# A change to a kernel

A Trainium2 kernel in Tile for eight cores. Each change is traced through the code before it is run; then its result is given, and at the end why.

## The inputs

From the reference program:

~~~python
kernel_name = 'mk_adj_resnorm_d2_adj_r2_9e1e99'
~~~

The reference program's inputs, by name, type and shape, before any split over the cores:

~~~text
x: bfloat16 [64, 128, 256]
adj: bfloat16 [64, 128, 128]
L0_gnn_Wv: bfloat16 [256, 256]
L0_gnn_bv: bfloat16 [256]
L0_gnn_aw: bfloat16 [512, 1]
L0_gnn_ab: bfloat16 [1]
L0_gnn_Wk: bfloat16 [3, 256, 256]
L0_gnn_bk: bfloat16 [3, 256]
L1_gnn_Wq_w: bfloat16 [256, 256]
L1_gnn_Wq_b: bfloat16 [256]
L1_gnn_Wk_w: bfloat16 [256, 256]
L1_gnn_Wk_b: bfloat16 [256]
L1_gnn_Wv_w: bfloat16 [256, 256]
L1_gnn_Wv_b: bfloat16 [256]
~~~

## The kernel

This version passes the check below.

~~~python
import concourse.bass as bass
import concourse.tile as tile
from concourse import mybir
from concourse.libnrt import ArmIdentity
from concourse.masks import make_identity
from concourse.kernels.custom_comms.operand import get_peer_info
BF = mybir.dt.bfloat16
F32 = mybir.dt.float32
ALU = mybir.AluOpType
ACTF = mybir.ActivationFunctionType
ENG = mybir.EngineType
NCORE = 8
NODE = 128
G = 2
NP = 4
D = 256
N = 128
BANKS = 8
STAGGER = 3500
def input_shard_spec():
    eight = ("core_a", "core_b", "hbm")
    return {"x": (eight, None, None), "adj": (eight, None, None)}
class Op:
    def __init__(self, name, alts, deps, alloc, free, lag):
        self.name, self.alts, self.deps = name, alts, deps
        self.alloc, self.free, self.lag = alloc, free, lag
        self.users = []
        self.start = self.end = None
class Plan:
    LAT = {"PE": 270, "ACT": 160, "DVE": 160, "POOL": 180, "LOAD": 0}
    def __init__(self):
        self.ops, self.by = [], {}
    def op(self, name, alts, deps=(), alloc=None, free=(), lag=0):
        o = Op(name, alts, [self.by[d] for d in deps], alloc, free, lag)
        for d in o.deps:
            d.users.append(o)
        self.ops.append(o)
        self.by[name] = o
        return o
    def schedule(self, bonus):
        for o in reversed(self.ops):
            dur = min(a[1] for a in o.alts)
            o.cp = dur + max([u.cp + self.LAT[o.alts[0][0]] for u in o.users], default=0)
        prio = {o: o.cp + bonus(o) for o in self.ops}
        free_at = {}
        banks = BANKS
        freeing = []
        pend = {}
        for o in self.ops:
            for b in o.free:
                pend[b] = pend.get(b, 0) + 1
        bank_t = [0] * BANKS
        left = list(self.ops)
        out = []
        while left:
            best = None
            for o in left:
                if any(d.end is None for d in o.deps):
                    continue
                if o.alloc and not bank_t:
                    continue
                ready = max([d.end + self.LAT[d.eng] for d in o.deps], default=0)
                if o.alloc:
                    ready = max(ready, min(bank_t))
                for eng, dur, fn in o.alts:
                    s = max(ready, free_at.get(eng, 0)) if eng != "LOAD" else 0
                    key = (s, -prio[o], s + dur)
                    if best is None or key < best[0]:
                        best = (key, o, eng, dur, fn, s)
            key, o, eng, dur, fn, s = best
            if len(o.alts) > 1:
                ready = max([d.end + self.LAT[d.eng] for d in o.deps], default=0)
                if o.alloc:
                    ready = max(ready, min(bank_t))
                cand = min(
                    (max(ready, free_at.get(a[0], 0)) + a[1], i) for i, a in enumerate(o.alts)
                )
                eng, dur, fn = o.alts[cand[1]]
                s = max(ready, free_at.get(eng, 0))
            o.start, o.end, o.eng, o.fn = s, s + dur, eng, fn
            if eng != "LOAD":
                free_at[eng] = o.end
            if o.alloc:
                bank_t.remove(min(bank_t))
            for b in o.free:
                pend[b] -= 1
                if pend[b] == 0:
                    bank_t.append(o.end + 200)
            left.remove(o)
            out.append(o)
        out.sort(key=lambda o: o.start)
        return out
def kernel(tc: tile.TileContext, ins: dict, outs: list) -> None:
    nc = tc.nc
    out = outs[0]
    x, adj = ins["x"], ins["adj"]
    Wv0, bv0, aw, ab = ins["L0_gnn_Wv"], ins["L0_gnn_bv"], ins["L0_gnn_aw"], ins["L0_gnn_ab"]
    Wk0, bk0 = ins["L0_gnn_Wk"], ins["L0_gnn_bk"]
    Wqw, Wqb = ins["L1_gnn_Wq_w"], ins["L1_gnn_Wq_b"]
    Wkw, Wkb = ins["L1_gnn_Wk_w"], ins["L1_gnn_Wk_b"]
    Wvw, Wvb = ins["L1_gnn_Wv_w"], ins["L1_gnn_Wv_b"]
    mm = nc.tensor.matmul
    tr = nc.tensor.transpose
    act = nc.scalar.activation
    V = nc.vector
    arms = {}
    for k in range(NODE):
        a = ArmIdentity(k, n=NODE)
        arms[a.logical] = a
    with (
        tc.tile_pool(name="keep", bufs=1) as kp,
        tc.tile_pool(name="ps", bufs=BANKS, space=bass.MemoryType.PSUM) as ps,
    ):
        gather = [kp.tile([128, NCORE - 1, G * D], BF, name=f"gather{p}") for p in range(NP)]
        nc.scalar.preload_act_table_set("natural_log_exp_and_others")
        def bank(shape, name, dt=F32):
            return ps.tile(shape, dt, name=name, tag="bank")
        def sb(shape, name, dt=BF):
            return kp.tile(shape, dt, name=name)
        warm = sb([128, 512], "warm")
        V.memset(warm[:], 0.0)
        ident = sb([128, 128], "ident")
        make_identity(nc, ident[:])
        ones = sb([128, 128], "ones")
        V.memset(ones[:], 1.0)
        eps5 = sb([128, 1], "eps5", F32)
        V.memset(eps5[:], 1e-5)
        eps12 = sb([128, 1], "eps12", F32)
        V.memset(eps12[:], 1e-12)
        xall = sb([128, NP * G, D], "xall")
        aall = sb([128, NP * G, N], "aall")
        def load_x(a, b, eng):
            eng.dma_start(out=xall[:, a:b, :], in_=x[a:b].rearrange("g n d -> n g d"))
        def load_adj(a, b, eng):
            eng.dma_start(out=aall[:, a:b, :], in_=adj[a:b].rearrange("g n d -> n g d"))
        def wtile(name, src):
            t = sb([128, 2, 256], name)
            return t, src.rearrange("(c p) o -> p c o", p=128)
        rows = sb([10, 128], "rows")
        ab_bc = sb([128, 1], "ab_bc")
        bk_sb = sb([3, 256], "bk0")
        bvw_bc = sb([128, 256], "bvw_bc")
        wv0_sb, wv0_src = wtile("wv0", Wv0)
        wk0_sb = sb([128, 6, 256], "wk0")
        load_x(0, 2, nc.sync)
        nc.scalar.dma_start(out=wv0_sb[:], in_=wv0_src)
        nc.gpsimd.dma_start(out=rows[0:4, :], in_=aw[:, :].rearrange("(r p) o -> r (p o)", p=128))
        nc.gpsimd.dma_start(out=rows[4:6, :], in_=bv0[:].rearrange("(r p) -> r p", p=128))
        nc.gpsimd.dma_start(out=rows[6:8, :], in_=Wqb[:].rearrange("(r p) -> r p", p=128))
        nc.gpsimd.dma_start(out=rows[8:10, :], in_=Wkb[:].rearrange("(r p) -> r p", p=128))
        nc.gpsimd.dma_start(out=ab_bc[:], in_=ab[:].partition_broadcast(128))
        load_adj(0, 4, nc.sync)
        nc.scalar.dma_start(out=wk0_sb[:], in_=Wk0[:, :, :].rearrange("k (c p) o -> p (k c) o", p=128))
        load_x(2, 4, nc.sync)
        load_x(4, 8, nc.sync)
        nc.gpsimd.dma_start(out=bk_sb[:], in_=bk0[:, :])
        wq_sb, s = wtile("wq", Wqw)
        nc.gpsimd.dma_start(out=wq_sb[:], in_=s)
        wk_sb, s = wtile("wk", Wkw)
        nc.gpsimd.dma_start(out=wk_sb[:], in_=s)
        wvv_sb, s = wtile("wvv", Wvw)
        nc.gpsimd.dma_start(out=wvv_sb[:], in_=s)
        load_adj(4, 8, nc.sync)
        nc.gpsimd.dma_start(out=bvw_bc[:], in_=Wvb[:].partition_broadcast(128))
        xs = [xall[:, G * p : G * p + G, :] for p in range(NP)]
        ads = [aall[:, G * p : G * p + G, :] for p in range(NP)]
        P = Plan()
        t = {}
        pe = lambda cols, fn: [("PE", int(cols / 1.95) + 20, fn)]
        any_bf = lambda n, f: [
            ("DVE", int(65 + n / 1.92), lambda: f(V.tensor_copy)),
            ("ACT", int(51 + n / 1.2), lambda: f(nc.scalar.copy)),
        ]
        any_f32 = lambda n, f: [
            ("ACT", int(51 + n / 1.2), lambda: f(nc.scalar.copy)),
            ("DVE", int(65 + n / 0.96), lambda: f(V.tensor_copy)),
        ]
        def load(name, at):
            o = P.op(name, [("LOAD", at, lambda: None)])
            return o
        load("l_x.0", 2500)
        load("l_rows", 3600)
        load("l_wv0", 2900)
        load("l_a.0", 3300)
        load("l_a.1", 3300)
        load("l_wk0", 4300)
        load("l_x.1", 4700)
        load("l_x.2", 5400)
        load("l_x.3", 5400)
        load("l_wq", 6000)
        load("l_wk", 6400)
        load("l_wvv", 6800)
        load("l_a.2", 7200)
        load("l_a.3", 7200)
        load("l_bvw", 7600)
        def warmup():
            w = bank([128, 512], "wu")
            for _ in range(8):
                mm(w[:], lhsT=warm[:, 0:128], rhs=warm[:], start=True, stop=True)
        P.op("warm", [("PE", 2300, warmup)])
        def f():
            tp = t["wvtp"] = bank([128, 2, 256], "wvtp", BF)
            for o in range(2):
                for m in range(2):
                    tr(tp[:, o, m * 128 : m * 128 + 128], wv0_sb[:, m, o * 128 : o * 128 + 128], ident[:])
            t["rtp"] = bank([128, 10], "rtp", BF)
            tr(t["rtp"][:], rows[:], ident[0:10, 0:10])
        P.op("u_tp", pe(640, f), ["l_wv0", "l_rows"], alloc="utp")
        def f(cp=None):
            t["wv0T"] = sb([128, 2, 256], "wv0T")
            V.tensor_copy(t["wv0T"][:], t["wvtp"][:])
            t["cols"] = sb([128, 10], "cols")
            V.tensor_copy(t["cols"][:], t["rtp"][:])
            t["bv_bc"] = sb([128, 2, 128], "bv_bc")
            V.tensor_copy(t["bv_bc"][:], t["rtp"][:, 4:6].to_broadcast([128, 2, 128]))
        P.op("u_ev", [("DVE", 331 + 70 + 200, f)], ["u_tp"], free=["utp"])
        def f():
            up = t["up"] = bank([128, 6], "up")
            wv0T, cols = t["wv0T"], t["cols"]
            aw_h = [cols[:, 0:4].rearrange("p (h c) -> p c h", h=2)[:, c, :] for c in range(2)]
            for m in range(2):
                for c in range(2):
                    mm(up[:, 2 * m : 2 * m + 2], lhsT=wv0T[:, c, m * 128 : m * 128 + 128], rhs=aw_h[c],
                       start=c == 0, stop=c == 1)
            for c in range(2):
                mm(up[:, 4:6], lhsT=t["bv_bc"][:, c, :], rhs=aw_h[c], start=c == 0, stop=c == 1)
        P.op("u_mm", pe(400, f), ["u_ev"], alloc="ups")
        def f():
            ub = t["u_bc"] = sb([128, 4, 128], "u_bc")
            V.tensor_copy(ub[:], t["up"][:, 0:4].to_broadcast([128, 4, 128]))
            cu = sb([128, 2], "cu", F32)
            V.tensor_copy(cu[:], t["up"][:, 4:6])
            cst = t["cst"] = sb([128, 1], "cst", F32)
            V.scalar_tensor_tensor(out=cst[:], in0=cu[:, 0:1], scalar=cu[:, 1:2], in1=ab_bc[:],
                                   op0=ALU.add, op1=ALU.add)
            cst2 = t["cst02"] = sb([128, 1], "cst02", F32)
            V.tensor_scalar(out=cst2[:], in0=cst[:], scalar1=0.2, scalar2=None, op0=ALU.mult)
        P.op("u", [("DVE", 600 + 70 + 400, f)], ["u_mm"], free=["ups"])
        def f():
            mt = t["mt_ps"] = bank([128, 2, 256], "mt_ps")
            for m in range(2):
                for c in range(2):
                    mm(mt[:, m, :], lhsT=wk_sb[:, c, m * 128 : m * 128 + 128], rhs=wq_sb[:, c, :],
                       start=c == 0, stop=c == 1)
        P.op("mt_mm", pe(1024, f), ["l_wq", "l_wk"], alloc="mtp")
        def f(cp):
            t["mt"] = sb([128, 2, 256], "mt")
            cp(t["mt"][:], t["mt_ps"][:])
        P.op("mt", any_f32(512, f), ["mt_mm"], free=["mtp"])
        def f():
            tp = t["wvvtp"] = bank([128, 2, 2, 128], "wvvtp", BF)
            for c in range(2):
                for o in range(2):
                    tr(tp[:, c, o, :], wvv_sb[:, o, c * 128 : c * 128 + 128], ident[:])
        P.op("wvT_tp", pe(512, f), ["l_wvv"], alloc="wvvp")
        def f(cp):
            t["wvT"] = sb([128, 2, 256], "wvT")
            cp(t["wvT"][:], t["wvvtp"][:].rearrange("p c o n -> p c (o n)"))
        P.op("wvT", any_bf(512, f), ["wvT_tp"], free=["wvvp"])
        def f():
            t["bq_bc"] = sb([128, 2, 128], "bq_bc")
            V.tensor_copy(t["bq_bc"][:], t["cols"][:, 6:8].to_broadcast([128, 2, 128]))
        P.op("bq_bc", [("DVE", 200, f)], ["u_ev"])
        def f():
            gp = t["gp"] = bank([128, 5], "gp")
            cols = t["cols"]
            for m in range(2):
                for c in range(2):
                    mm(gp[:, m : m + 1], lhsT=wq_sb[:, c, m * 128 : m * 128 + 128], rhs=cols[:, 8 + c : 9 + c],
                       start=c == 0, stop=c == 1)
            for m in range(2):
                for c in range(2):
                    mm(gp[:, 2 + m : 3 + m], lhsT=wk_sb[:, c, m * 128 : m * 128 + 128],
                       rhs=cols[:, 6 + c : 7 + c], start=c == 0, stop=c == 1)
            for c in range(2):
                mm(gp[:, 4:5], lhsT=t["bq_bc"][:, c, :], rhs=cols[:, 8 + c : 9 + c], start=c == 0, stop=c == 1)
        P.op("gv_mm", pe(600, f), ["bq_bc", "l_wq", "l_wk"], alloc="gvp")
        def f():
            gv = t["gv"] = sb([128, 5], "gv", F32)
            V.tensor_copy(gv[:], t["gp"][:])
            cv = t["cv_bc"] = sb([128, 2, 128], "cv_bc")
            V.tensor_copy(cv[:], t["gp"][:, 2:4].to_broadcast([128, 2, 128]))
        P.op("gv", [("DVE", 70 + 330, f)], ["gv_mm"], free=["gvp"])
        def pair(p):
            k = lambda s: f"{s}.{p}"
            T = {}
            t[p] = T
            def S(name, alts, deps=(), alloc=None, free=()):
                glob = lambda d: d if d in P.by else k(d)
                P.op(k(name), alts, [glob(d) for d in deps],
                     alloc=alloc and k(alloc), free=[k(b) for b in free])
            def w(shape, name, dt=BF):
                T[name] = sb(shape, f"{name}_{p}", dt)
                return T[name]
            def f():
                tp = T["xtp"] = bank([128, 2, G, 128], f"xtp_{p}", BF)
                for g in range(G):
                    for c in range(2):
                        tr(tp[:, c, g, :], xs[p][:, g, c * 128 : c * 128 + 128], ident[:])
            S("x_tp", pe(512, f), ["l_x"], alloc="xtp")
            def f(cp):
                cp(w([128, 2, G, 128], "xT")[:], T["xtp"][:])
            S("xT", any_bf(512, f), ["x_tp"], free=["xtp"])
            def f():
                tp = T["atp"] = bank([128, G, 128], f"atp_{p}", BF)
                for g in range(G):
                    tr(tp[:, g, :], ads[p][:, g, :], ident[:])
            S("a_tp", pe(256, f), ["l_a"], alloc="atp")
            def f(cp):
                cp(w([128, G, 128], "adjT")[:], T["atp"][:])
            S("adjT", any_bf(256, f), ["a_tp"], free=["atp"])
            def f():
                z = T["z"] = bank([128, G, 128], f"z_{p}")
                xT, ub = T["xT"], t["u_bc"]
                for c in range(2):
                    mm(z[:], lhsT=ub[:, 2 * c + 1, :], rhs=xT[:, c], start=c == 0, stop=False)
                for g in range(G):
                    for c in range(2):
                        mm(z[:, g, :], lhsT=xT[:, c, g, :], rhs=ub[:, 2 * c, :], start=False,
                           stop=c == 1 and g == G - 1)
            S("z", pe(1024, f), ["xT", "u"], alloc="z")
            def f():
                act(w([128, G, 128], "e1")[:], T["z"][:], ACTF.Exp, bias=t["cst"][:])
            S("e1", [("ACT", 340, f)], ["z"], free=["z"])
            def f():
                act(w([128, G, 128], "e2")[:], T["z"][:], ACTF.Exp, bias=t["cst02"][:], scale=0.2)
            S("e2", [("ACT", 340, f)], ["z"], free=["z"])
            def f():
                V.tensor_tensor(out=w([128, G, 128], "em")[:], in0=T["e1"][:], in1=T["e2"][:], op=ALU.max)
            S("em", [("DVE", 202, f)], ["e1", "e2"])
            def f():
                V.tensor_tensor(out=w([128, G, 128], "al")[:], in0=T["em"][:], in1=T["adjT"][:], op=ALU.mult)
            S("al", [("DVE", 202, f)], ["em", "adjT"])
            def f():
                r = T["rs"] = bank([128, G, 128], f"rs_{p}")
                mm(r[:], lhsT=ones[:], rhs=T["al"][:], start=True, stop=True)
            S("rs", pe(256, f), ["al"], alloc="rs")
            def f():
                act(w([128, G, 128], "lrs", F32)[:], T["rs"][:], ACTF.Ln, bias=eps12[:])
            S("lrs", [("ACT", 340, f)], ["rs"], free=["rs"])
            def f():
                act(w([128, G, 128], "ri")[:], T["lrs"][:], ACTF.Exp, scale=-1.0)
            S("ri", [("ACT", 310, f)], ["lrs"])
            def f():
                V.tensor_tensor(out=w([128, G, 128], "TT")[:], in0=T["al"][:], in1=T["ri"][:], op=ALU.mult)
            S("TT", [("DVE", 202, f)], ["al", "ri"])
            def f():
                p2 = T["p2"] = bank([128, G, 256], f"p2_{p}")
                for g in range(G):
                    for c in range(2):
                        mm(p2[:, g, :], lhsT=T["xT"][:, c, g, :], rhs=wk0_sb[:, 4 + c, :],
                           start=c == 0, stop=c == 1)
            S("p2", pe(1024, f), ["xT", "l_wk0"], alloc="p2")
            def f(cp):
                cp(w([128, G, 256], "p2s")[:], T["p2"][:])
            S("p2s", any_f32(512, f), ["p2"], free=["p2"])
            def f():
                v = T["v"] = bank([128, G, 256], f"v_{p}")
                for g in range(G):
                    for c in range(2):
                        mm(v[:, g, :], lhsT=T["xT"][:, c, g, :], rhs=wk0_sb[:, 2 + c, :], start=c == 0, stop=False)
                    mm(v[:, g, :], lhsT=T["TT"][:, g, :], rhs=T["p2s"][:, g, :], start=False, stop=True)
            S("v", pe(1536, f), ["p2s", "TT"], alloc="v")
            def f(cp):
                cp(w([128, G, 256], "vs")[:], T["v"][:])
            S("vs", any_f32(512, f), ["v"], free=["v"])
            def f():
                h = T["h"] = bank([128, G, 256], f"h_{p}")
                for g in range(G):
                    mm(h[:, g, :], lhsT=ones[0:3, :], rhs=bk_sb[:], start=True, stop=False)
                    for c in range(2):
                        mm(h[:, g, :], lhsT=T["xT"][:, c, g, :], rhs=wk0_sb[:, c, :], start=False, stop=False)
                    mm(h[:, g, :], lhsT=T["TT"][:, g, :], rhs=T["vs"][:, g, :], start=False, stop=True)
            S("h", pe(2048, f), ["vs"], alloc="h")
            def f():
                V.scalar_tensor_tensor(out=w([128, G, 256], "y")[:], in0=T["h"][:], scalar=0.0, in1=xs[p][:],
                                       op0=ALU.max, op1=ALU.add)
            S("y", [("DVE", 602, f)], ["h"], free=["h"])
            def norm(src, pre, dst, choices):
                def f():
                    mv = w([128, G, 2], pre + "mv", F32)
                    bs = [w([128, 6], f"{pre}bs{g}", F32) for g in range(G)]
                    for g in range(G):
                        V.bn_stats(bs[g][:], T[src][:, g, :])
                    for g in range(G):
                        V.bn_aggr(mv[:, g, :], bs[g][:])
                S(pre + "st", [("DVE", 860, f)], [src])
                def f():
                    act(w([128, G], pre + "ln", F32)[:], T[pre + "mv"][:, :, 1], ACTF.Ln, bias=eps5[:])
                S(pre + "ln", [("ACT", 190, f)], [pre + "st"])
                def f():
                    act(w([128, G], pre + "rstd", F32)[:], T[pre + "ln"][:], ACTF.Exp, scale=-0.5)
                S(pre + "rstd", [("ACT", 100, f)], [pre + "ln"])
                def ap(eng):
                    def f():
                        d = T[dst] if dst in T else w([128, G, 256], dst)
                        mv, rstd = T[pre + "mv"], T[pre + "rstd"]
                        for g in range(G):
                            eng.tensor_scalar(
                                out=d[:, g, :], in0=T[src][:, g, :], scalar1=mv[:, g, 0:1],
                                scalar2=rstd[:, g : g + 1], op0=ALU.subtract, op1=ALU.mult,
                            )
                    return f
                alts = {"DVE": ("DVE", 512, ap(V)), "POOL": ("POOL", 2380, ap(nc.gpsimd))}
                S(dst, [alts[c] for c in choices], [pre + "rstd"])
            norm("y", "a", "x1", ["DVE"])
            def f():
                tp = T["x1tp"] = bank([128, 2, G, 128], f"x1tp_{p}", BF)
                for g in range(G):
                    for c in range(2):
                        tr(tp[:, c, g, :], T["x1"][:, g, c * 128 : c * 128 + 128], ident[:])
            S("x1_tp", pe(512, f), ["x1"], alloc="x1tp")
            def f(cp):
                cp(w([128, 2, G, 128], "x1T")[:], T["x1tp"][:])
            S("x1T", any_bf(512, f), ["x1_tp"], free=["x1tp"])
            def f():
                b = w([128, G, 256], "x1b")
                for g in range(G):
                    nc.gpsimd.tensor_tensor(out=b[:, g, :], in0=T["x1"][:, g, :], in1=bvw_bc[:], op=ALU.add)
            S("x1b", [("POOL", 1250, f)], ["x1", "l_bvw"])
            def f():
                yt = T["yt"] = bank([128, 2, G, 128], f"yt_{p}")
                for m in range(2):
                    for c in range(2):
                        mm(yt[:, m], lhsT=t["mt"][:, c, m * 128 : m * 128 + 128], rhs=T["x1T"][:, c],
                           start=c == 0, stop=c == 1)
            S("yt", pe(1024, f), ["x1T", "mt"], alloc="yt")
            def f():
                ys = w([128, 2, G, 128], "yts")
                for m in range(2):
                    act(ys[:, m], T["yt"][:, m], ACTF.Identity, bias=t["gv"][:, m : m + 1])
            def f2():
                ys = w([128, 2, G, 128], "yts")
                for m in range(2):
                    V.tensor_scalar(out=ys[:, m], in0=T["yt"][:, m], scalar1=t["gv"][:, m : m + 1],
                                    scalar2=None, op0=ALU.add)
            S("yts", [("ACT", 716, f), ("DVE", 790, f2)], ["yt", "gv"], free=["yt"])
            def f():
                v2 = T["v2"] = bank([128, G, 256], f"v2_{p}")
                for g in range(G):
                    for c in range(2):
                        mm(v2[:, g, :], lhsT=T["x1T"][:, c, g, :], rhs=t["wvT"][:, c, :], start=c == 0, stop=c == 1)
            S("v2", pe(1024, f), ["x1T", "wvT"], alloc="v2")
            def f(cp):
                cp(w([128, G, 256], "v2s")[:], T["v2"][:])
            S("v2s", any_f32(512, f), ["v2"], free=["v2"])
            def f():
                wt = T["w"] = bank([128, G, 130], f"w_{p}")
                for g in range(G):
                    for c in range(2):
                        mm(wt[:, g, 0:128], lhsT=T["x1T"][:, c, g, :], rhs=t["cv_bc"][:, c, :], start=c == 0, stop=False)
                    for c in range(2):
                        mm(wt[:, g, 0:128], lhsT=T["yts"][:, c, g, :], rhs=T["x1T"][:, c, g, :], start=False, stop=c == 1)
            S("w", pe(1024, f), ["yts", "gv"], alloc="w")
            def f():
                act(w([128, G, 128], "ex")[:], T["w"][:, :, 0:128], ACTF.Exp, bias=t["gv"][:, 4:5])
            S("ex", [("ACT", 340, f)], ["w"])
            def f():
                V.tensor_tensor(out=w([128, G, 128], "a2")[:], in0=T["ex"][:], in1=T["adjT"][:], op=ALU.mult)
            S("a2", [("DVE", 202, f)], ["ex"])
            def f():
                o = T["o"] = bank([128, G, 256], f"o_{p}")
                for g in range(G):
                    mm(T["w"][:, g, 128:129], lhsT=T["a2"][:, g, :], rhs=ones[:, 0:1], start=True, stop=True)
                    mm(o[:, g, :], lhsT=T["a2"][:, g, :], rhs=T["v2s"][:, g, :], start=True, stop=True)
            S("o", pe(620, f), ["a2", "v2s"], alloc="o")
            def f():
                V.reciprocal(w([128, G], "r2", F32)[:], T["w"][:, :, 128])
            S("r2", [("DVE", 77, f)], ["o"], free=["w"])
            def f():
                y2 = w([128, G, 256], "y2")
                for g in range(G):
                    V.scalar_tensor_tensor(
                        out=y2[:, g, :], in0=T["o"][:, g, :], scalar=T["r2"][:, g : g + 1], in1=T["x1b"][:, g, :],
                        op0=ALU.mult, op1=ALU.add,
                    )
            S("y2", [("DVE", 792, f)], ["r2", "x1b"], free=["o"])
            norm("y2", "b", "fin", ["DVE", "POOL"])
            S("xch", [("POOL", 700, lambda: exchange(p))], ["fin"])
        for p in range(NP):
            pair(p)
        with tc.collective(
            replica_groups=[list(range(NCORE))], shared_outs=[g[:] for g in gather], sems=NP
        ) as cc:
            def exchange(p):
                fin = t[p]["fin"]
                total = 0
                for r in range(1, NCORE):
                    total += bin(get_peer_info(arms[r].pa, arms[0].pa).peer_dma_mask).count("1")
                for arm in tc.SwitchCoreId([ENG.Pool, ENG.SP], n=NODE):
                    r = arm.logical % NCORE
                    root = arms[arm.logical - r]
                    if r:
                        info = get_peer_info(arm.pa, root.pa)
                        cc.remote_dma(
                            gather[p][:, r - 1, :], fin[:].rearrange("p g d -> p (g d)"),
                            remote_sem=cc.sems[p], pid=info.peer_pid,
                            routing_id=info.peer_routing_id, dma_engine_mask=info.peer_dma_mask,
                        )
                    else:
                        if p == 0:
                            cc.wait_entry_barrier(synchronizes=[gather[p][:]])
                        cc.wait_inc(cc.sems[p], total, acquire=[gather[p][:]])
                        nc.sync.dma_start(
                            out=out[G * p : G * p + G].rearrange("g n d -> n g d"), in_=fin[:]
                        )
                        for g in range(G):
                            nc.sync.dma_start(
                                out=out[:, :, :].rearrange("(r b) n d -> n r b d", r=NCORE)[:, 1:, G * p + g, :],
                                in_=gather[p][:, :, g * D : g * D + D],
                            )
            def bonus(o):
                return STAGGER * (NP - 1 - int(o.name[-1])) if "." in o.name else 20000
            order = P.schedule(bonus)
            with tc.manual_schedule():
                for o in order:
                    o.fn()
~~~

## The check

Each version is built for the chip and then run in the instruction-level simulator with its race detector on. The run must end, and the outputs must be finite and agree with the reference within bounds. A version can fail by a data race, a semaphore race, a deadlock, NaN or inf, wrong values, a read of memory that it has not written, or a refusal by the build. The simulator fills memory that was never written with NaN and refuses most reads of bytes that still belong to an earlier tile. Tile gives a tile its slot at its first write; tiles of one tag take their slots in the order in which the code first writes them, while other ready work may be reordered; a deadlock over slots is found when the kernel is built.

## Change 1, to the kernel above

~~~diff
--- before.py
+++ after.py
@@ -27,7 +27,7 @@
         self.users = []
         self.start = self.end = None
 class Plan:
-    LAT = {"PE": 270, "ACT": 160, "DVE": 160, "POOL": 180, "LOAD": 0}
+    LAT = {"PE": 270, "ACT": 160, "DVE": 160, "POOL": 180, "LOAD": 0, "STORE": 0}
     def __init__(self):
         self.ops, self.by = [], {}
     def op(self, name, alts, deps=(), alloc=None, free=(), lag=0):
@@ -136,31 +136,37 @@
         def wtile(name, src):
             t = sb([128, 2, 256], name)
             return t, src.rearrange("(c p) o -> p c o", p=128)
-        rows = sb([10, 128], "rows")
+        awr = sb([4, 128], "awr")
+        bvr = sb([2, 128], "bvr")
+        bqr = sb([2, 128], "bqr")
+        bkr = sb([2, 128], "bkr")
         ab_bc = sb([128, 1], "ab_bc")
         bk_sb = sb([3, 256], "bk0")
         bvw_bc = sb([128, 256], "bvw_bc")
         wv0_sb, wv0_src = wtile("wv0", Wv0)
         wk0_sb = sb([128, 6, 256], "wk0")
+        wk0_src = Wk0[:, :, :].rearrange("k (c p) o -> p (k c) o", p=128)
+        two = lambda v: v[:].rearrange("(r p) -> r p", p=128)
+        nc.scalar.dma_start(out=wv0_sb[:], in_=wv0_src)
+        nc.sync.dma_start(out=awr[:], in_=aw[:, :].rearrange("(r p) o -> r (p o)", p=128))
         load_x(0, 2, nc.sync)
-        nc.scalar.dma_start(out=wv0_sb[:], in_=wv0_src)
-        nc.gpsimd.dma_start(out=rows[0:4, :], in_=aw[:, :].rearrange("(r p) o -> r (p o)", p=128))
-        nc.gpsimd.dma_start(out=rows[4:6, :], in_=bv0[:].rearrange("(r p) -> r p", p=128))
-        nc.gpsimd.dma_start(out=rows[6:8, :], in_=Wqb[:].rearrange("(r p) -> r p", p=128))
-        nc.gpsimd.dma_start(out=rows[8:10, :], in_=Wkb[:].rearrange("(r p) -> r p", p=128))
+        nc.scalar.dma_start(out=bvr[:], in_=two(bv0))
+        nc.sync.dma_start(out=wk0_sb[:, 4:6, :], in_=wk0_src[:, 4:6, :])
+        load_x(2, 4, nc.sync)
+        nc.sync.dma_start(out=wk0_sb[:, 0:4, :], in_=wk0_src[:, 0:4, :])
+        load_adj(0, 4, nc.sync)
+        load_x(4, 8, nc.sync)
+        load_adj(4, 8, nc.sync)
         nc.gpsimd.dma_start(out=ab_bc[:], in_=ab[:].partition_broadcast(128))
-        load_adj(0, 4, nc.sync)
-        nc.scalar.dma_start(out=wk0_sb[:], in_=Wk0[:, :, :].rearrange("k (c p) o -> p (k c) o", p=128))
-        load_x(2, 4, nc.sync)
-        load_x(4, 8, nc.sync)
         nc.gpsimd.dma_start(out=bk_sb[:], in_=bk0[:, :])
+        nc.gpsimd.dma_start(out=bqr[:], in_=two(Wqb))
+        nc.gpsimd.dma_start(out=bkr[:], in_=two(Wkb))
         wq_sb, s = wtile("wq", Wqw)
         nc.gpsimd.dma_start(out=wq_sb[:], in_=s)
         wk_sb, s = wtile("wk", Wkw)
         nc.gpsimd.dma_start(out=wk_sb[:], in_=s)
         wvv_sb, s = wtile("wvv", Wvw)
         nc.gpsimd.dma_start(out=wvv_sb[:], in_=s)
-        load_adj(4, 8, nc.sync)
         nc.gpsimd.dma_start(out=bvw_bc[:], in_=Wvb[:].partition_broadcast(128))
         xs = [xall[:, G * p : G * p + G, :] for p in range(NP)]
         ads = [aall[:, G * p : G * p + G, :] for p in range(NP)]
@@ -175,67 +181,78 @@
             ("ACT", int(51 + n / 1.2), lambda: f(nc.scalar.copy)),
             ("DVE", int(65 + n / 0.96), lambda: f(V.tensor_copy)),
         ]
+        def dve_pool(f):
+            return [("DVE", 202, lambda: f(V)), ("POOL", 640, lambda: f(nc.gpsimd))]
         def load(name, at):
             o = P.op(name, [("LOAD", at, lambda: None)])
             return o
-        load("l_x.0", 2500)
-        load("l_rows", 3600)
-        load("l_wv0", 2900)
-        load("l_a.0", 3300)
-        load("l_a.1", 3300)
-        load("l_wk0", 4300)
-        load("l_x.1", 4700)
-        load("l_x.2", 5400)
-        load("l_x.3", 5400)
-        load("l_wq", 6000)
-        load("l_wk", 6400)
-        load("l_wvv", 6800)
-        load("l_a.2", 7200)
-        load("l_a.3", 7200)
-        load("l_bvw", 7600)
+        for name, at in (
+            ("l_aw", 2300), ("l_wv0", 3100), ("l_bv", 3500), ("l_x.0", 3500), ("l_w2", 4200), ("l_x.1", 4700),
+            ("l_w10", 5400), ("l_a.0", 6000), ("l_a.1", 6000), ("l_x.2", 6900), ("l_x.3", 6900),
+            ("l_a.2", 7300), ("l_a.3", 7300), ("l_sm", 6000), ("l_wq", 7500), ("l_wk", 7900),
+            ("l_wvv", 8300), ("l_bvw", 8600),
+        ):
+            load(name, at)
+        def fill(n):
+            for _ in range(n):
+                mm(t["wu"][:, 0:256], lhsT=warm[:, 0:128], rhs=warm[:, 0:256], start=True, stop=True)
         def warmup():
-            w = bank([128, 512], "wu")
-            for _ in range(8):
-                mm(w[:], lhsT=warm[:, 0:128], rhs=warm[:], start=True, stop=True)
-        P.op("warm", [("PE", 2300, warmup)])
+            t["wu"] = bank([128, 512], "wu")
+            for _ in range(5):
+                mm(t["wu"][:], lhsT=warm[:, 0:128], rhs=warm[:], start=True, stop=True)
+        P.op("warm", [("PE", 2200, warmup)])
+        def f():
+            t["awp"] = bank([128, 4], "awp", BF)
+            tr(t["awp"][:], awr[:], ident[0:4, 0:4])
+        P.op("aw_tp", pe(64, f), ["l_aw"], alloc="awp")
+        def f(cp):
+            t["awc"] = sb([128, 2, 2], "awc")
+            cp(t["awc"][:], t["awp"][:].rearrange("p (h c) -> p c h", h=2))
+        P.op("awc", any_bf(4, f), ["aw_tp"], free=["awp"])
         def f():
             tp = t["wvtp"] = bank([128, 2, 256], "wvtp", BF)
             for o in range(2):
                 for m in range(2):
                     tr(tp[:, o, m * 128 : m * 128 + 128], wv0_sb[:, m, o * 128 : o * 128 + 128], ident[:])
-            t["rtp"] = bank([128, 10], "rtp", BF)
-            tr(t["rtp"][:], rows[:], ident[0:10, 0:10])
-        P.op("u_tp", pe(640, f), ["l_wv0", "l_rows"], alloc="utp")
-        def f(cp=None):
+        P.op("u_tp", pe(512, f), ["l_wv0"], alloc="utp")
+        def f():
             t["wv0T"] = sb([128, 2, 256], "wv0T")
             V.tensor_copy(t["wv0T"][:], t["wvtp"][:])
-            t["cols"] = sb([128, 10], "cols")
-            V.tensor_copy(t["cols"][:], t["rtp"][:])
-            t["bv_bc"] = sb([128, 2, 128], "bv_bc")
-            V.tensor_copy(t["bv_bc"][:], t["rtp"][:, 4:6].to_broadcast([128, 2, 128]))
-        P.op("u_ev", [("DVE", 331 + 70 + 200, f)], ["u_tp"], free=["utp"])
-        def f():
-            up = t["up"] = bank([128, 6], "up")
-            wv0T, cols = t["wv0T"], t["cols"]
-            aw_h = [cols[:, 0:4].rearrange("p (h c) -> p c h", h=2)[:, c, :] for c in range(2)]
+        P.op("u_ev", [("DVE", 331, f)], ["u_tp"], free=["utp"])
+        def f():
+            up = t["up"] = bank([128, 4], "up")
             for m in range(2):
                 for c in range(2):
-                    mm(up[:, 2 * m : 2 * m + 2], lhsT=wv0T[:, c, m * 128 : m * 128 + 128], rhs=aw_h[c],
-                       start=c == 0, stop=c == 1)
+                    mm(up[:, 2 * m : 2 * m + 2], lhsT=t["wv0T"][:, c, m * 128 : m * 128 + 128],
+                       rhs=t["awc"][:, c, :], start=c == 0, stop=c == 1)
+        P.op("u_mm", pe(250, f), ["u_ev", "awc"], alloc="ups")
+        for h, nm in ((1, "ui"), (0, "uj")):
+            def f(cp, h=h, nm=nm):
+                ub = t[nm] = sb([128, 2, 128], nm)
+                cp(ub[:], t["up"][:].rearrange("p (m h) -> p h m", h=2)[:, h, :].to_broadcast([128, 2, 128]))
+            P.op(nm, any_f32(256, f), ["u_mm"], free=["ups"])
+        def f():
+            t["bvp"] = bank([128, 2], "bvp", BF)
+            tr(t["bvp"][:], bvr[:], ident[0:2, 0:2])
+        P.op("bv_tp", pe(64, f), ["l_bv"], alloc="bvp")
+        def f():
+            t["bv_bc"] = sb([128, 2, 128], "bv_bc")
+            V.tensor_copy(t["bv_bc"][:], t["bvp"][:].to_broadcast([128, 2, 128]))
+        P.op("bv_bc", [("DVE", 330, f)], ["bv_tp"], free=["bvp"])
+        def f():
+            cp = t["cp"] = bank([128, 2], "cp")
             for c in range(2):
-                mm(up[:, 4:6], lhsT=t["bv_bc"][:, c, :], rhs=aw_h[c], start=c == 0, stop=c == 1)
-        P.op("u_mm", pe(400, f), ["u_ev"], alloc="ups")
-        def f():
-            ub = t["u_bc"] = sb([128, 4, 128], "u_bc")
-            V.tensor_copy(ub[:], t["up"][:, 0:4].to_broadcast([128, 4, 128]))
+                mm(cp[:], lhsT=t["bv_bc"][:, c, :], rhs=t["awc"][:, c, :], start=c == 0, stop=c == 1)
+        P.op("c_mm", pe(130, f), ["bv_bc", "awc"], alloc="cp")
+        def f():
             cu = sb([128, 2], "cu", F32)
-            V.tensor_copy(cu[:], t["up"][:, 4:6])
+            V.tensor_copy(cu[:], t["cp"][:])
             cst = t["cst"] = sb([128, 1], "cst", F32)
             V.scalar_tensor_tensor(out=cst[:], in0=cu[:, 0:1], scalar=cu[:, 1:2], in1=ab_bc[:],
                                    op0=ALU.add, op1=ALU.add)
             cst2 = t["cst02"] = sb([128, 1], "cst02", F32)
             V.tensor_scalar(out=cst2[:], in0=cst[:], scalar1=0.2, scalar2=None, op0=ALU.mult)
-        P.op("u", [("DVE", 600 + 70 + 400, f)], ["u_mm"], free=["ups"])
+        P.op("cst", [("DVE", 520, f)], ["c_mm", "l_sm"], free=["cp"])
         def f():
             mt = t["mt_ps"] = bank([128, 2, 256], "mt_ps")
             for m in range(2):
@@ -258,22 +275,29 @@
             cp(t["wvT"][:], t["wvvtp"][:].rearrange("p c o n -> p c (o n)"))
         P.op("wvT", any_bf(512, f), ["wvT_tp"], free=["wvvp"])
         def f():
+            t["qkp"] = bank([128, 4], "qkp", BF)
+            tr(t["qkp"][:, 0:2], bqr[:], ident[0:2, 0:2])
+            tr(t["qkp"][:, 2:4], bkr[:], ident[0:2, 0:2])
+        P.op("qk_tp", pe(128, f), ["l_sm"], alloc="qkp")
+        def f():
+            t["cols"] = sb([128, 4], "cols")
+            V.tensor_copy(t["cols"][:], t["qkp"][:])
             t["bq_bc"] = sb([128, 2, 128], "bq_bc")
-            V.tensor_copy(t["bq_bc"][:], t["cols"][:, 6:8].to_broadcast([128, 2, 128]))
-        P.op("bq_bc", [("DVE", 200, f)], ["u_ev"])
+            V.tensor_copy(t["bq_bc"][:], t["qkp"][:, 0:2].to_broadcast([128, 2, 128]))
+        P.op("bq_bc", [("DVE", 400, f)], ["qk_tp"], free=["qkp"])
         def f():
             gp = t["gp"] = bank([128, 5], "gp")
             cols = t["cols"]
             for m in range(2):
                 for c in range(2):
-                    mm(gp[:, m : m + 1], lhsT=wq_sb[:, c, m * 128 : m * 128 + 128], rhs=cols[:, 8 + c : 9 + c],
+                    mm(gp[:, m : m + 1], lhsT=wq_sb[:, c, m * 128 : m * 128 + 128], rhs=cols[:, 2 + c : 3 + c],
                        start=c == 0, stop=c == 1)
             for m in range(2):
                 for c in range(2):
                     mm(gp[:, 2 + m : 3 + m], lhsT=wk_sb[:, c, m * 128 : m * 128 + 128],
-                       rhs=cols[:, 6 + c : 7 + c], start=c == 0, stop=c == 1)
+                       rhs=cols[:, c : c + 1], start=c == 0, stop=c == 1)
             for c in range(2):
-                mm(gp[:, 4:5], lhsT=t["bq_bc"][:, c, :], rhs=cols[:, 8 + c : 9 + c], start=c == 0, stop=c == 1)
+                mm(gp[:, 4:5], lhsT=t["bq_bc"][:, c, :], rhs=cols[:, 2 + c : 3 + c], start=c == 0, stop=c == 1)
         P.op("gv_mm", pe(600, f), ["bq_bc", "l_wq", "l_wk"], alloc="gvp")
         def f():
             gv = t["gv"] = sb([128, 5], "gv", F32)
@@ -311,46 +335,46 @@
             S("adjT", any_bf(256, f), ["a_tp"], free=["atp"])
             def f():
                 z = T["z"] = bank([128, G, 128], f"z_{p}")
-                xT, ub = T["xT"], t["u_bc"]
+                xT = T["xT"]
                 for c in range(2):
-                    mm(z[:], lhsT=ub[:, 2 * c + 1, :], rhs=xT[:, c], start=c == 0, stop=False)
-                for g in range(G):
-                    for c in range(2):
-                        mm(z[:, g, :], lhsT=xT[:, c, g, :], rhs=ub[:, 2 * c, :], start=False,
+                    mm(z[:], lhsT=t["ui"][:, c, :], rhs=xT[:, c], start=c == 0, stop=False)
+                for g in range(G):
+                    for c in range(2):
+                        mm(z[:, g, :], lhsT=xT[:, c, g, :], rhs=t["uj"][:, c, :], start=False,
                            stop=c == 1 and g == G - 1)
-            S("z", pe(1024, f), ["xT", "u"], alloc="z")
+            S("z", pe(1024, f), ["xT", "ui", "uj"], alloc="z")
             def f():
                 act(w([128, G, 128], "e1")[:], T["z"][:], ACTF.Exp, bias=t["cst"][:])
-            S("e1", [("ACT", 340, f)], ["z"], free=["z"])
+            S("e1", [("ACT", 358, f)], ["z", "cst"], free=["z"])
             def f():
                 act(w([128, G, 128], "e2")[:], T["z"][:], ACTF.Exp, bias=t["cst02"][:], scale=0.2)
-            S("e2", [("ACT", 340, f)], ["z"], free=["z"])
-            def f():
-                V.tensor_tensor(out=w([128, G, 128], "em")[:], in0=T["e1"][:], in1=T["e2"][:], op=ALU.max)
-            S("em", [("DVE", 202, f)], ["e1", "e2"])
-            def f():
-                V.tensor_tensor(out=w([128, G, 128], "al")[:], in0=T["em"][:], in1=T["adjT"][:], op=ALU.mult)
-            S("al", [("DVE", 202, f)], ["em", "adjT"])
+            S("e2", [("ACT", 358, f)], ["z", "cst"], free=["z"])
+            def f(eng):
+                eng.tensor_tensor(out=w([128, G, 128], "em")[:], in0=T["e1"][:], in1=T["e2"][:], op=ALU.max)
+            S("em", dve_pool(f), ["e1", "e2"])
+            def f(eng):
+                eng.tensor_tensor(out=w([128, G, 128], "al")[:], in0=T["em"][:], in1=T["adjT"][:], op=ALU.mult)
+            S("al", dve_pool(f), ["em", "adjT"])
             def f():
                 r = T["rs"] = bank([128, G, 128], f"rs_{p}")
                 mm(r[:], lhsT=ones[:], rhs=T["al"][:], start=True, stop=True)
             S("rs", pe(256, f), ["al"], alloc="rs")
             def f():
                 act(w([128, G, 128], "lrs", F32)[:], T["rs"][:], ACTF.Ln, bias=eps12[:])
-            S("lrs", [("ACT", 340, f)], ["rs"], free=["rs"])
+            S("lrs", [("ACT", 358, f)], ["rs"], free=["rs"])
             def f():
                 act(w([128, G, 128], "ri")[:], T["lrs"][:], ACTF.Exp, scale=-1.0)
             S("ri", [("ACT", 310, f)], ["lrs"])
-            def f():
-                V.tensor_tensor(out=w([128, G, 128], "TT")[:], in0=T["al"][:], in1=T["ri"][:], op=ALU.mult)
-            S("TT", [("DVE", 202, f)], ["al", "ri"])
+            def f(eng):
+                eng.tensor_tensor(out=w([128, G, 128], "TT")[:], in0=T["al"][:], in1=T["ri"][:], op=ALU.mult)
+            S("TT", dve_pool(f), ["al", "ri"])
             def f():
                 p2 = T["p2"] = bank([128, G, 256], f"p2_{p}")
                 for g in range(G):
                     for c in range(2):
                         mm(p2[:, g, :], lhsT=T["xT"][:, c, g, :], rhs=wk0_sb[:, 4 + c, :],
                            start=c == 0, stop=c == 1)
-            S("p2", pe(1024, f), ["xT", "l_wk0"], alloc="p2")
+            S("p2", pe(1024, f), ["xT", "l_w2"], alloc="p2")
             def f(cp):
                 cp(w([128, G, 256], "p2s")[:], T["p2"][:])
             S("p2s", any_f32(512, f), ["p2"], free=["p2"])
@@ -360,7 +384,7 @@
                     for c in range(2):
                         mm(v[:, g, :], lhsT=T["xT"][:, c, g, :], rhs=wk0_sb[:, 2 + c, :], start=c == 0, stop=False)
                     mm(v[:, g, :], lhsT=T["TT"][:, g, :], rhs=T["p2s"][:, g, :], start=False, stop=True)
-            S("v", pe(1536, f), ["p2s", "TT"], alloc="v")
+            S("v", pe(1536, f), ["p2s", "TT", "l_w10"], alloc="v")
             def f(cp):
                 cp(w([128, G, 256], "vs")[:], T["v"][:])
             S("vs", any_f32(512, f), ["v"], free=["v"])
@@ -371,7 +395,7 @@
                     for c in range(2):
                         mm(h[:, g, :], lhsT=T["xT"][:, c, g, :], rhs=wk0_sb[:, c, :], start=False, stop=False)
                     mm(h[:, g, :], lhsT=T["TT"][:, g, :], rhs=T["vs"][:, g, :], start=False, stop=True)
-            S("h", pe(2048, f), ["vs"], alloc="h")
+            S("h", pe(2048, f), ["vs", "l_sm"], alloc="h")
             def f():
                 V.scalar_tensor_tensor(out=w([128, G, 256], "y")[:], in0=T["h"][:], scalar=0.0, in1=xs[p][:],
                                        op0=ALU.max, op1=ALU.add)
@@ -401,9 +425,19 @@
                                 scalar2=rstd[:, g : g + 1], op0=ALU.subtract, op1=ALU.mult,
                             )
                     return f
-                alts = {"DVE": ("DVE", 512, ap(V)), "POOL": ("POOL", 2380, ap(nc.gpsimd))}
+                def on_act():
+                    d = T[dst] if dst in T else w([128, G, 256], dst)
+                    mv, rstd = T[pre + "mv"], T[pre + "rstd"]
+                    nm = w([128, G], pre + "nm", F32)
+                    V.scalar_tensor_tensor(out=nm[:], in0=mv[:, :, 0], scalar=-1.0, in1=rstd[:],
+                                           op0=ALU.mult, op1=ALU.mult)
+                    for g in range(G):
+                        act(d[:, g, :], T[src][:, g, :], ACTF.Identity, bias=nm[:, g : g + 1],
+                            scale=rstd[:, g : g + 1])
+                alts = {"DVE": ("DVE", 512, ap(V)), "POOL": ("POOL", 2380, ap(nc.gpsimd)),
+                        "ACT": ("ACT", 1050, on_act)}
                 S(dst, [alts[c] for c in choices], [pre + "rstd"])
-            norm("y", "a", "x1", ["DVE"])
+            norm("y", "a", "x1", ["DVE", "ACT"])
             def f():
                 tp = T["x1tp"] = bank([128, 2, G, 128], f"x1tp_{p}", BF)
                 for g in range(G):
@@ -454,10 +488,10 @@
             S("w", pe(1024, f), ["yts", "gv"], alloc="w")
             def f():
                 act(w([128, G, 128], "ex")[:], T["w"][:, :, 0:128], ACTF.Exp, bias=t["gv"][:, 4:5])
-            S("ex", [("ACT", 340, f)], ["w"])
-            def f():
-                V.tensor_tensor(out=w([128, G, 128], "a2")[:], in0=T["ex"][:], in1=T["adjT"][:], op=ALU.mult)
-            S("a2", [("DVE", 202, f)], ["ex"])
+            S("ex", [("ACT", 358, f)], ["w"])
+            def f(eng):
+                eng.tensor_tensor(out=w([128, G, 128], "a2")[:], in0=T["ex"][:], in1=T["adjT"][:], op=ALU.mult)
+            S("a2", dve_pool(f), ["ex", "adjT"])
             def f():
                 o = T["o"] = bank([128, G, 256], f"o_{p}")
                 for g in range(G):
@@ -475,8 +509,9 @@
                         op0=ALU.mult, op1=ALU.add,
                     )
             S("y2", [("DVE", 792, f)], ["r2", "x1b"], free=["o"])
-            norm("y2", "b", "fin", ["DVE", "POOL"])
-            S("xch", [("POOL", 700, lambda: exchange(p))], ["fin"])
+            norm("y2", "b", "fin", ["DVE", "POOL", "ACT"])
+            S("xch", [("POOL", 500, lambda: exchange(p))], ["fin"])
+            S("sto", [("STORE", 2912, lambda: None)], ["xch"])
         for p in range(NP):
             pair(p)
         with tc.collective(
@@ -509,9 +544,21 @@
                                 out=out[:, :, :].rearrange("(r b) n d -> n r b d", r=NCORE)[:, 1:, G * p + g, :],
                                 in_=gather[p][:, :, g * D : g * D + D],
                             )
+            def fillers(order):
+                at = 0
+                for o in order:
+                    if o.eng != "PE":
+                        continue
+                    if o.start > 9500:
+                        break
+                    n = int((o.start - at) / 140) if o.name != "warm" else 0
+                    if n > 0:
+                        o.fn = (lambda fn=o.fn, n=min(n, 10): (fill(n), fn()))
+                    at = o.end
             def bonus(o):
                 return STAGGER * (NP - 1 - int(o.name[-1])) if "." in o.name else 20000
             order = P.schedule(bonus)
+            fillers(order)
             with tc.manual_schedule():
                 for o in order:
                     o.fn()
~~~

### Trace

1. Hunks in order.
 - `LAT` gains "STORE".
 - `rows` [10,128] splits into `awr` [4,128] and `bvr`, `bqr`, `bkr` [2,128]. The loads move between queues, and `wk0_sb` is filled by two DMAs, `[:, 4:6, :]` and `[:, 0:4, :]`.
 - `dve_pool` is new and the load names change. `wu` (PSUM, tag "bank") stays reachable through `t["wu"]` for `fill`.
 - The `u` chain splits into `awp`/`awc`, `wvtp`, `up` [128,4], `ui`/`uj`, `bvp`/`bv_bc`, `cp`/`cst`. `cols` shrinks to 4 columns, filled from `qkp`.
 - `z`, `e1`, `e2`, `p2`, `v`, `h`, `a2` get new dependencies. `em`, `al`, `TT`, `a2` may go to Pool.
 - `norm` gains `on_act` with tile `nm`. A `sto` op with no instructions is added.
 - `fillers` wraps PE ops with dummy matmuls.

2. Who writes each new operand? `awr` is filled whole by one DMA, and `tr(t["awp"][:], awr[:], ident[0:4, 0:4])` gives [128,4]. `bvr`, `bqr` and `bkr` are likewise whole [2,128] tiles. `wk0_sb` rows 4:6 and 0:4 together cover 0..5, and `p2` reads 4+c, `v` 2+c, `h` c. In `wk0_src` the merged (k c) index equals 2k+c, so slice 4:6 is k=2. Every byte is written by a DMA traced before its readers, and Tile orders them.

3. Are the new transposes legal? The Trainium skill's PSUM page says a 2-byte transpose writes pairs as 4-byte words, and odd counts or unaligned runs go wrong. The counts here are 4, 2, 2 and 2; the second `qkp` output starts at element 2, byte 4. All pairs are aligned words. A later transpose clears only written-bits, and nothing accumulates in `qkp`. Legal.

4. Is the algebra kept? Before, `u_bc` column 2m+h came from `up[:, 2m:2m+2]`. Now `up[:].rearrange("p (m h) -> p h m", h=2)[:, h, :]` picks columns h and 2+h. For `ui`, h=1: columns 1 and 3, the old `ub[:, 2*c+1, :]`. For `uj`, h=0: columns 0 and 2, the old `ub[:, 2*c, :]`. `awc[p,c,h]` equals the old `aw_h[c]`. `cp` sums over c of bv chunk times aw chunk, the old `up[:, 4:6]`. `cols` 0:2 is bq and 2:4 is bk; `gp[:, m]` uses 2+c (old 8+c), `gp[:, 2+m]` uses c (old 6+c), and the last uses 2+c with `bq_bc` from 0:2. All values agree.

5. Accumulation groups: `up` runs m=0 (c=0 start, c=1 stop), then m=1. The second start clears bits of the bank, but the first group is already closed. `cp` is one group in its own bank. `z` keeps one start at c=0 and the rest false. No partial sum is lost.

6. Does splitting `u` let two engines hit one bank? `ui` and `uj` both read `up`, and the plan gives roughly ACT 4581–4845 and DVE 4561–4892. Two reads by different engines would collide on silicon. Tile, however, serializes any same-bank pair of two engines within a tensor, so the second waits. The cost is time only.

7. `wu` is held across `fill`, yet `warm` has no `alloc`, so the plan counts 8 banks while one is taken. Could this deadlock over slots? PE by hand: warm 0–2200, aw_tp 2300–2352, u_tp 3100–3382, bv_tp 3500–3552, x_tp.0 3552–3834, u_mm 4143–4291, c_mm 4473–4559, x_tp.1 4700–4982, p2.0 4982–5527, z.0 5527–6072. Gaps of 140 or more: 748 before u_tp gives n=5, 309 before u_mm gives n=2, 182 before c_mm gives n=1, 141 before x_tp.1 gives n=1. From 4982 the PE is nearly full up to 9500, so `wu` is probably last written near 4700.

8. Live banks while `wu` lives: at 3552 `utp`, `bvp`, `xtp.0`; at 4473 `bvp`, `xtp.0`, `ups`, `cp`. That is 4 plus `wu`, against 8 slots. If a later gap carried a fill, the counts would be: at 6308 `cp`, `p2.0`, `z.0`, `qkp`, `atp.0`, `z.1`, which is 6; near 8000 `z.1`, `p2.1`, `xtp.2`, `atp.2`, `mtp`, which is 5; near 9136 about 6. With `wu` that is 7. After 9500 `if o.start > 9500: break` stops fills, so the later crowded phase has all 8 slots. No cycle appears.

9. Is the rest of the slot plan sound? An allocation starts no earlier than `o.end + 200` of the releasing op, and the list is sorted by start, so the releaser comes first in code. `ups` is freed only after both `ui` and `uj`, because `pend` is 2. The `u_tp` op used to write two banks for one `alloc`; now each has its own. Tighter than before.

10. `fillers` in Python: `warm` is the only PE op startable at 0, so `t["wu"]` exists before any `fill`. `fn=o.fn, n=min(n, 10)` are bound as defaults. `fill` writes only `wu`, which nobody reads, and PE matmuls land in program order. Closed.

11. Does every function run after the names it looks up? `z` waits on `ui`, `uj`; `e1` and `e2` on `cst`; `c_mm` on `bv_bc`, `awc`; `gv_mm` on `bq_bc`, which sets `cols`; `a2` now names `adjT`. No dependency mentions `l_rows`, `l_wk0` or `u` any longer. `l_w2`, `l_w10` and `l_sm` are global names in `P.by`. `dve_pool(f)` and `any_f32(256, f)` capture `f` as an argument, and `h`, `nm` are defaults. No stale closure.

12. `on_act`: `nm = (mean * -1) * rstd` on VectorE, shape [128,2], from `mv[:, :, 0]`; then Identity with scale `rstd` and bias `nm`, giving (x − mean)·rstd, the same as subtract then mult. The Trainium skill's ScalarE page allows scale and bias as [128,1] pointers, and cheap functions such as identity fill every table set. The VectorE-to-ScalarE hand-over is ordered by Tile. Correct.

13. Pool forms of `em`, `al`, `TT`, `a2`: inputs `e1`, `e2`, `em`, `adjT`, `al`, `ri`, `ex` and the outputs are all SBUF bf16 tiles, so GpSimd's ban on PSUM is not touched. `ui` on ScalarE reads PSUM fp32 with a step of 0 and writes SBUF, allowed by the access table.

14. Exchange: is `xch.0` still first, since the entry barrier is taken only at `p == 0`? Pair 0 has 3500 more priority than pair 1, its z comes first (5527 against 6308), and each later stage favours it, so it most likely leads. Semaphores are one per pair, and `total` and the arms are untouched. `sto` emits nothing; its engine has a `LAT` entry and no users. No wait lost its increment.

15. Weighing: the riskiest new access is the long-lived `wu` slot missing from the plan; the count of at most 6 other banks in the filled range, with `if o.start > 9500: break`, closes it. Next is the pair of reads of `up`, serialized by Tile. Residual doubt lies in the hand-made schedule's exact times. The forecast is a pass.

Verdict before the run: it passes the check (chance of passing: 86 in 100).

### Result

The version was refused by the build.

~~~text
AssertionError: tensor_tensor on nc.gpsimd: max with in0 dt.bfloat16, in1 dt.bfloat16 and out dt.bfloat16 has no Pool-engine datapath: with a floating-point out the Pool engine runs only pow, or add, subtract and mult on floating-point inputs (neuron-cc: NCC_IBIR766 "the Pool engine only supports pow/add/subtract/mult for float TensorTensor", or NCC_IXCG966 / NCC_IXCG083 when in0 is a 32- or 64-bit integer); use nc.vector.tensor_tensor
~~~

## Trying a fix

The build refuses `tensor_tensor` on `nc.gpsimd` with op max and bfloat16 for in0, in1 and out: with a floating-point output, Pool has only pow, or add, subtract and mult on floating-point inputs. The change made `em` offer `dve_pool(f)`, whose Pool entry calls `f(nc.gpsimd)`, and `em` is the one op there with `op=ALU.max`; the planner likely picked Pool for it while DVE was busy. Step 13 of the trace checked memory and dtypes but not the operation. `al`, `TT` and `a2` multiply, so their Pool forms stay. The repair must leave `em` only VectorE. `dve_pool(f)[:1]` keeps that entry and its bound `f`; a bare lambda written in `pair` would look up a later `f`.

~~~diff
--- before.py
+++ after.py
@@ -352,5 +352,5 @@
             def f(eng):
                 eng.tensor_tensor(out=w([128, G, 128], "em")[:], in0=T["e1"][:], in1=T["e2"][:], op=ALU.max)
-            S("em", dve_pool(f), ["e1", "e2"])
+            S("em", dve_pool(f)[:1], ["e1", "e2"])
             def f(eng):
                 eng.tensor_tensor(out=w([128, G, 128], "al")[:], in0=T["em"][:], in1=T["adjT"][:], op=ALU.mult)
~~~

With one alternative, every pair's `em` runs max on VectorE, and the remaining Pool `tensor_tensor` calls are mult or add. Durations used for priority are unchanged, because the minimum was already 202. The planned order can shift a little, so the bank count around the long-lived `wu`, which the plan does not reserve, is the main risk; the trace's count leaves a slot spare. A second build refusal behind the first is possible but unlikely. Chance of passing: 84 in 100.

The patched version passed the check.

The run confirms that keeping `em` off Pool is enough for the build and for the rest of the check; the patched version was not run on a chip. The patch cures the fault. It gives up only the planner's option of Pool for `em`; `al`, `TT` and `a2` keep theirs. The pass does not show which of those ops the plan placed on Pool, so each Pool form is not proven by itself. No other place to mend shows in the printed code.

## Why change 1 failed

The rule comes from the build's message: Pool's floating-point `tensor_tensor` is limited by operation, not only by memory and dtype. Before the change `em` called `V.tensor_tensor` and had a single DVE alternative, so the planner could not move it. Afterwards only the chosen alternative's function is called. The message names max on `nc.gpsimd`, which only `em` can issue, so the plan chose Pool for at least one pair's `em`. By `schedule`, Pool wins when DVE is busy more than 438 (640 − 202) past the later of `ready` and Pool's free time.

On a chip. The build refuses this version, so no program exists and nothing reaches a chip.

The trace in hindsight. Step 13 went wrong. It took the "Pool forms of `em`, `al`, `TT`, `a2`" together, checked that the operands are SBUF bf16 tiles outside PSUM, and closed without looking at each `op`. Among the compute instructions printed in the kernel before, Pool was offered only add in `x1b` and subtract with mult in `tensor_scalar`, and max stood only on `V`, so nothing printed there vouched for max on Pool. A count of DVE load against the 438 margin would then have told whether an `em` goes there.

Step 15 ranked `wu` as the riskiest access and missed the illegal operation; the patched version passed with `wu` and the fills left as they were.

To carry over. When a change lets a planner move an existing `tensor_tensor` to Pool, check each one's `op` and dtypes separately: by the message, floating-point output allows only pow, or add, subtract and mult on floating-point inputs. Remove an illegal alternative from the list itself, since a plan that happens not to choose it does not make it legal.
